# A change to a kernel

A Trainium2 kernel in raw Bass. Each change is traced through the code before it is run; then its result is given, and at the end why.

## The inputs

From the reference program:

~~~python
kernel_name = 'mk_vit_tower_cls_d2_tok_img512_r4_559c61'
~~~

The reference program's inputs, by name, type and shape:

~~~text
x: float32 [8, 32, 32, 29]
cls_tok: float32 [1, 1, 128]
L0_tok_W: float32 [29, 128]
L0_attn_Wq: float32 [128, 512]
L0_attn_Wk: float32 [128, 512]
L0_attn_Wv: float32 [128, 1024]
L0_attn_Wo: float32 [1024, 128]
L0_attn_bo: float32 [128]
L0_attn_gamma: float32 [128]
L0_attn_beta: float32 [128]
L0_ffn_W_q: float32 [128, 1024]
L0_ffn_keys: float32 [8, 64, 2, 64]
L0_ffn_down_embed: float32 [16384, 128]
L0_ffn_up_embed: float32 [16384, 128]
L1_attn_kernel: float32 [3, 128, 128]
L1_ffn_r_w1: float32 [128, 32]
L1_ffn_r_b1: float32 [32]
L1_ffn_r_w2: float32 [32, 3]
L1_ffn_r_b2: float32 [3]
L1_ffn_wq0: float32 [128, 128]
L1_ffn_wk0: float32 [128, 128]
L1_ffn_wv0: float32 [128, 128]
L1_ffn_wo0: float32 [128, 128]
L1_ffn_wq1: float32 [128, 128]
L1_ffn_wk1: float32 [128, 64]
L1_ffn_wv1: float32 [128, 64]
L1_ffn_wo1: float32 [128, 128]
L1_ffn_wq2: float32 [128, 128]
L1_ffn_wk2: float32 [128, 16]
L1_ffn_wv2: float32 [128, 16]
L1_ffn_wo2: float32 [128, 128]
~~~

## The kernel

This version passes the check below. Parts that the changes do not touch are left out, as marked.

~~~python
import math
from contextlib import ExitStack
import numpy as np
import concourse.bass as bass
from concourse import mybir
FP32 = mybir.dt.float32
I32 = mybir.dt.int32
FR = mybir.dt.float32r
ALU = mybir.AluOpType
ACT = mybir.ActivationFunctionType
AX = mybir.AxisListType.X
ds = bass.ds
B = 8
SEQ = 1025
F = 29
D = 128
H0, K0 = 8, 64
NE_HEADS, NKEYS, DKEY, TOPK = 8, 64, 64, 16
H1, K1 = 8, 16
KV_OPTS = (8, 4, 1)
RH = D // 4
T = 114
NT = 9
SP = T * NT
CH = 342
NC = SP // CH
LAST = SEQ - (NT - 1) * T
BANK = 512
RUN = [TOPK // (i + 1) for i in range(TOPK)]
START = [sum(RUN[:i]) for i in range(TOPK)]
NCAND = sum(RUN)
SINGLES = next(i for i in range(TOPK) if RUN[i] == 1)
REMOVED = -3.0e38
TH = NT * NE_HEADS
UNITS = H0 * NT
CHUNKS = H0 * NC
RANK0 = 2048
LN_EPS = 1e-5
POST_EPS = 1e-6
MASKED = -1.0e9
def lookahead_jobs():
    jobs = [(-1, 0, kind, 0, c) for kind in "qkv" for c in range(NC)]
    for s in range(UNITS + 10):
        head, r = s // NT, s % NT
        if s >= 9 and (s - 9) % 3 == 0 and (s - 9) // 3 < CHUNKS:
            jobs.append((s, 0, "o", (s - 9) // 3 // NC, (s - 9) // 3))
        if head + 1 < H0:
            if r % 3 != 0:
                n = 2 * (r // 3) + r % 3 - 1
                jobs.append((s, 0, "qk"[n // 3], head + 1, n % 3))
            if r in (6, 7, 8):
                jobs.append((s, 1, "v", head + 1, r - 6))
    return jobs
JOBS = lookahead_jobs()
def jobs_at(slot, place):
    return [i for i, job in enumerate(JOBS) if job[:2] == (slot, place)]
def splits_before(i):
    return sum(job[2] != "o" for job in JOBS[:i])
def splits_through(kind, head):
    return splits_before(max(i for i, job in enumerate(JOBS) if job[2:4] == (kind, head))) + 1
def job_bank(i):
    return i % 8 if i < 3 * NC else 7
def vit_kernel(nc, x, cls_tok, W, Wq, Wk, Wv, Wo, bo, gamma, beta, W_q, keys, down, up, qkv,
               r_w1, r_b1, r_w2, r_b2, wq, wk, wv, wo, pe, out):
    ctx = ExitStack()
    with ctx:
        def sb(name, shape, dt=FP32):
            return ctx.enter_context(nc.sbuf_tensor(name, shape, dt))
        def signal(name):
            return ctx.enter_context(nc.semaphore(name))
        ps = ctx.enter_context(nc.psum_tensor("ps", [128, 8 * BANK], FP32))
        def banks(first, n, p, w):
            return ps[0:p, first * BANK:(first + n) * BANK].rearrange("p (n w) -> p n w", n=n)[:, :, 0:w]
        ident = sb("ident", [128, 128])
        sum_row = sb("sum_row", [128, 128])
        marks = sb("marks", [128, 3, 2, K1])
        mark = sb("mark", [128, 3])
        q_sign = sb("q_sign", [128, 1])
        k_sign = sb("k_sign", [128, 1])
        ones1 = sb("ones1", [1, 128])
        rank_i = sb("rank_i", [T, NT], I32)
        rank = sb("rank", [T, NT])
        base = sb("base", [T, NT, D])
        w_tok = sb("w_tok", [F, D])
        w_q0 = sb("w_q0", [D, H0, 2 * K0])
        w_k0 = sb("w_k0", [D, H0, 2 * K0])
# ... lines 87 to 106 left out
        h = sb("h", [T, NT, D])
        h_new = sb("h_new", [T, NT, D])
        xn = sb("xn", [T, NT, D])
        xnT = sb("xnT", [D, SP])
        y = sb("y", [T, NT, D])
# ... lines 112 to 122 left out
        WIDE = 17424
        arena_words = WIDE + 2 * NT * CH + 4
        arena = nc.lookup_mloc(sb("arena", [128, arena_words])).addr
        def place(name, word, shape, dt=FP32):
            word = (word + 7) // 8 * 8
            words = (math.prod(shape[1:]) + 7) // 8 * 8
            assert word + words <= arena_words
            return nc.alloc_sbuf_tensor_at(name, shape, dt, offset=arena + 4 * word), word + words
        big, o = place("big", 0, [128, WIDE])
        q_parts, o = place("q_parts", 0, [128, 2, SP], FR)
# ... lines 133 to 156 left out
        hexp, o = place("hexp", o, [T, NT, NCAND])
        top, o = place("top", free_later, [T, 2, 2, NE_HEADS, TOPK])
        simw, o = place("simw", o, [T, 2 * NE_HEADS, NKEYS])
        cand, o = place("cand", o, [T, 2, NE_HEADS, NCAND])
        left, o = place("left", o, [T, 2, NE_HEADS, NCAND])
        prob, o = place("prob", o, [T, 4, NE_HEADS, NCAND])
        best, o = place("best", o, [T, 2, NE_HEADS, TOPK])
        wexp, o = place("wexp", o, [T, NT, NCAND])
        wexpT = stage[0:NCAND, 0:SP]
        max_high = sb("max_high", [T, UNITS], FR)
        loaded = signal("loaded")
        cls_loaded = signal("cls_loaded")
        pool_setup = signal("pool_setup")
        dve_setup = signal("dve_setup")
        setup_T = signal("setup_T")
        setup_copied = signal("setup_copied")
        setup_sim = signal("setup_sim")
        setup_done = signal("setup_done")
        go_pool, go_act, go_dve, go_pe = (signal("go_" + e) for e in ("pool", "act", "dve", "pe"))
        x_loaded = signal("x_loaded")
        stored = signal("stored")
        xT_ps = signal("xT_ps")
        xT_ready = signal("xT_ready")
        tok_ready = signal("tok_ready")
        STAGES = ("first", "lookup", "second", "last")
        xn_ready = [signal(f"xn_ready_{stage_}") for stage_ in STAGES]
        xnT_ps = [signal(f"xnT_ps_{stage_}") for stage_ in STAGES]
        xnT_ready = [signal(f"xnT_ready_{stage_}") for stage_ in STAGES]
        job_ps = signal("job_ps")
        high_done = signal("high_done")
        rest_done = signal("rest_done")
        score_ps = signal("score_ps")
        score_sb = signal("score_sb")
        masked = signal("masked")
        prob_ready = signal("prob_ready")
        probT_ps = signal("probT_ps")
        probT_high = signal("probT_high")
        probT_sb = signal("probT_sb")
        pv_done = signal("pv_done")
        oT_ready = signal("oT_ready")
        oproj_done = signal("oproj_done")
        y_added = signal("y_added")
        sim_ps = signal("sim_ps")
        sim_read = signal("sim_read")
        top_ready = signal("top_ready")
        cand_ready = signal("cand_ready")
        marked = signal("marked")
        weighed = signal("weighed")
        wsum_ready = signal("wsum_ready")
# ... lines 206 to 247 left out
        QUADS = 2 * NC * NT
        LOOK_STEP = QUADS // NT
# ... lines 250 to 261 left out
        NLOAD = [0]
        block = ctx.enter_context(nc.Block())
        def end_round(eng, go):
            eng.drain().then_inc(arrived, 1)
            eng.wait_ge(go, 1)
            eng.sem_clear(go)
        @block.sync
        def _(sp):
            def load(dst, src):
                NLOAD[0] += 16
                sp.dma_start(dst, src).then_inc(loaded, 16)
            sp.dma_start(base[:], pe.rearrange("(t p) d -> p t d", p=T)).then_inc(cls_loaded, 16)
            load(w_tok[:], W)
            for twice in range(2):
# ... lines 276 to 307 left out
            sp.wait_ge(cls_loaded, 16)
            sp.dma_start(base[0:1, 0, :], cls_tok[0, :, :]).then_inc(cls_loaded, 16)
            xs = x.rearrange("b h w f -> b (h w) f")
            def load_image(b):
                xb = xs[ds(b, 1), :, :].rearrange("b s f -> (b s) f")
                sp.dma_start(xin[1:T, 0, :], xb[0:T - 1, :]).then_inc(x_loaded, 16)
                sp.dma_start(xin[:, 1:NT - 1, :], xb[T - 1:T * (NT - 1) - 1, :]
                             .rearrange("(t p) f -> p t f", p=T)).then_inc(x_loaded, 16)
                sp.dma_start(xin[0:LAST, NT - 1, :], xb[T * (NT - 1) - 1:SEQ - 1, :]).then_inc(x_loaded, 16)
            def finish(b):
                sp.wait_ge(round_done, 1)
                ob = out[ds(b, 1), :, :].rearrange("b s d -> (b s) d")
                sp.dma_start(ob[0:T * (NT - 1), :].rearrange("(t p) d -> p t d", p=T),
                             y[:, 0:NT - 1, :]).then_inc(stored, 16)
                sp.dma_start(ob[T * (NT - 1):SEQ, :], y[0:LAST, NT - 1, :]).then_inc(stored, 16)
            def next_round():
                sp.wait_ge(arrived, 4)
                sp.sem_clear(range(in_round[0].num, in_round[-1].num + 1))
                for go in (go_pool, go_act, go_dve, go_pe):
                    sp.sem_inc(go, 1)
# ... lines 328 to 349 left out
        NL = NLOAD[0]
        @block.gpsimd
        def _(pool):
# ... lines 353 to 361 left out
            nc.gpsimd.affine_select(out=ident[:], in_=ident[:], compare_op=ALU.not_equal, fill=1.0,
                                    base=0, pattern=[[-1, 128]], channel_multiplier=1)
            nc.gpsimd.affine_select(out=sum_row[:].rearrange("p (j c) -> p j c", c=32),
                                    in_=sum_row[:].rearrange("p (j c) -> p j c", c=32),
                                    compare_op=ALU.not_equal, fill=1.0, base=-K1,
                                    pattern=[[-32, 4], [0, 32]], channel_multiplier=1)
            for n, (first, width) in enumerate(((2 * K1, K1), (K1, K1), (3 * K1, 2))):
                nc.gpsimd.affine_select(out=marks[:, n, :, 0:width], in_=marks[:, n, :, 0:width],
                                        compare_op=ALU.not_equal, fill=1.0, base=-first,
                                        pattern=[[-64, 2], [-1, width]], channel_multiplier=1)
            nc.gpsimd.iota(rank_i[:], pattern=[[-T, NT]], base=RANK0,
                           channel_multiplier=-1).then_inc(pool_setup, 1)
            def one_round(new, old):
                done = [0]
                def link(ins):
                    done[0] += 1
                    ins.then_inc(pool_seq, 1)
                    pool.wait_ge(pool_seq, done[0])
                if old:
                    for k in range(2):
                        pool.wait_ge(rs_part, k + 1)
                        nc.gpsimd.partition_all_reduce(small[0:T, 4 + k:5 + k], small[0:T, 2 + k:3 + k], T,
                                                       bass.bass_isa.ReduceOp.max).then_inc(rs_all, 1)
                    pool.wait_ge(xn_ready[3], 1)
                    nc.gpsimd.memset(v2, 0.0)
                    nc.gpsimd.memset(mpad[:], 0.0).then_inc(pads_zero, 1)
                    pool.wait_ge(pads_zero, 1)
                    nc.gpsimd.memset(v2[:, :, :, K1:K1 + 1], 1.0).then_inc(pads_zero, 1)
                for t in range(NT + 2 if new else 0):
                    if t < NT:
                        pool.wait_ge(top_ready, t + 1)
                        sums, logits = cand[:, t % 2, :, :], prob[:, t % 4, :, :]
                        sx, sy = top[:, t % 2, 0, :, :], top[:, t % 2, 1, :, :]
                        for i in range(SINGLES):
                            n = RUN[i]
                            nc.gpsimd.tensor_tensor(sums[:, :, START[i]:START[i] + n],
                                                    sx[:, :, i:i + 1].broadcast_to([T, NE_HEADS, n]),
                                                    sy[:, :, 0:n], ALU.add)
                        n = TOPK - SINGLES
                        nc.gpsimd.tensor_tensor(sums[:, :, START[SINGLES]:NCAND], sx[:, :, SINGLES:TOPK],
                                                sy[:, :, 0:1].broadcast_to([T, NE_HEADS, n]),
                                                ALU.add).then_inc(cand_ready, 1)
                        pool.wait_ge(cand_ready, t + 1)
                        nc.gpsimd.tensor_tensor(logits, sums, sums[:, :, 0:1].broadcast_to([T, NE_HEADS, NCAND]),
# ... lines 406 to 409 left out
                        pool.wait_ge(cexp_done, u + 1)
                        marks_, w = left[:, u % 2, :, :], prob[:, u % 4, :, :]
                        link(nc.gpsimd.tensor_scalar(marks_, marks_, REMOVED, None, ALU.is_equal))
                        nc.gpsimd.tensor_tensor(w, w, marks_, ALU.mult).then_inc(weighed, 1)
                    u = t - 2
                    if 0 <= u < NT:
                        pool.wait_ge(wsum_ready, u + 1)
                        w = prob[:, u % 4, :, :]
                        over = rrec[:, NE_HEADS * u:NE_HEADS * (u + 1)].rearrange("p (g a) -> p g a", a=1)
                        nc.gpsimd.tensor_tensor(w, w, over.broadcast_to([T, NE_HEADS, NCAND]),
                                                ALU.mult).then_inc(wnorm_ready, 1)
                end_round(pool, go_pool)
            one_round(True, False)
            with pool.Fori(1, B) as b:
                one_round(True, True)
            one_round(False, True)
        @block.scalar
        def _(act):
            def copy(dst, src):
                return nc.scalar.activation(dst, src, ACT.Copy)
            def one_round(new, old):
                def normed_T(k):
                    act.wait_ge(xnT_ps[k], 1)
                    copy((xnT_look if k == 1 else xnT)[:].rearrange("p (c w) -> p c w", c=NC),
                         banks(0, 3, D, CH)).then_inc(xnT_ready[k], 1)
                def patches(n):
                    act.wait_ge(xT_ps, n)
                    copy(xinT[:].rearrange("p (c w) -> p c w", c=NC), banks(0, 3, F, CH)).then_inc(xT_ready, 1)
                def result_chunk(gc):
                    g, c = gc // NC, gc % NC
                    act.wait_ge(pv3_quad, (gc + 1) * NT)
                    copy(o2T[:, g, CH * c:CH * (c + 1)], ps[:, 4 * BANK:4 * BANK + CH]).then_inc(o3_sb, 1)
                def look_exp(t):
                    act.wait_ge(logit_ready, t + 1)
                    nc.scalar.activation(prob[:, t % 4, :, :], prob[:, t % 4, :, :], ACT.Exp).then_inc(cexp_done, 1)
                def look_hidden():
                    act.wait_ge(hexp_ps, 1)
                    nc.scalar.activation(hexp[:], ps[0:T, 7 * BANK:7 * BANK + NT * NCAND].rearrange(
                        "p (t c) -> p t c", t=NT), ACT.Gelu).then_inc(gelu_done, 1)
                def first_half():
                    if not old:
                        patches(1)
                    normed_T(0)
                    def high_part(i):
                        _, _, kind, head, c = JOBS[i]
                        act.wait_ge(job_ps, splits_before(i) + 1)
                        bank = ps[:, job_bank(i) * BANK:(job_bank(i) + 1) * BANK]
                        if kind == "v":
                            copy(v_high[:, head % 2, 3 * c:3 * c + 3, :].rearrange("p t d -> p (t d)"),
                                 bank[0:T, 0:3 * D]).then_inc(high_done, 1)
                        else:
                            dst = q_parts if kind == "q" else k_high
                            copy(dst[:, head % 2, CH * c:CH * (c + 1)], bank[:, 0:CH]).then_inc(high_done, 1)
                    for i in jobs_at(-1, 0):
                        high_part(i)
                    for s in range(UNITS + 10):
                        if s < UNITS:
# ... lines 467 to 469 left out
                            copy(ring[:, s % 3, :].rearrange("p (c w) -> p c w", c=NC),
                                 banks(0, 3, T, CH)).then_inc(score_sb, 1)
                        for i in jobs_at(s, 0):
                            if JOBS[i][2] != "o":
# ... lines 474 to 489 left out
                        if 0 <= u < UNITS:
# ... lines 491 to 495 left out
                            copy(dst[:, :, :, T * j:T * (j + 1)],
                                 banks(3, 3, T, CH).rearrange("p i (k q) -> p i k q", k=3)).then_inc(probT_high, 1)
                def second_half():
                    normed_T(2)
                    act.wait_ge(q1_ps, 1)
                    nc.scalar.activation(q1T.rearrange("p (c w) -> p c w", c=NC), banks(0, 3, D, CH),
                                         ACT.Copy, scale=0.125).then_inc(q1_act, 1)
                    for s in range(NT + 1):
# ... lines 504 to 511 left out
                        if u >= 0:
# ... lines 513 to 515 left out
                            copy(pt1[:, u % 2, :, :].rearrange("p (i k) q -> p i (k q)", i=NC),
                                 banks(3, 3, T, CH)).then_inc(p1T_sb, 1)
                    if new:
                        normed_T(1)
# ... lines 520 to 525 left out
                    for i in range(8):
# ... lines 527 to 530 left out
                        if i % 2 == 0:
                            copy(dst, banks(0, 3, D, CH)).then_inc(q2_act, 1)
                        else:
                            nc.scalar.activation(dst, banks(3, 3, D, CH), ACT.Identity,
                                                 bias=mark[:, 2:3], scale=1.0).then_inc(q2_act, 1)
                if new:
                    first_half()
                if old:
                    second_half()
                else:
                    normed_T(1)
                    look_hidden()
                for m in range(QUADS + LOOK_STEP):
                    if old and m < QUADS:
                        kk = LAST if m % NT == NT - 1 else T
                        for n in (2 * m, 2 * m + 1):
                            act.wait_ge(s3_ps, n + 1)
                            if n >= 4:
                                act.wait_ge(pv3_quad, n // 2 - 1)
                            nc.scalar.activation(p2[0:kk, n % 4, :, :], banks(2 * (n % 2), 2, kk, CH),
                                                 ACT.Exp).then_inc(p3_ready, 1)
                    if old and m > 0 and m % NT == 0 and m <= QUADS:
                        result_chunk(m // NT - 1)
                    if new and m > LOOK_STEP and m % LOOK_STEP == 2:
                        look_exp(m // LOOK_STEP - 1)
                if new:
                    patches(1 if old else 2)
                    act.wait_ge(wexpT_ps, 1)
                    copy(wexpT.rearrange("p (c w) -> p c w", c=NC), banks(3, 3, NCAND, CH)).then_inc(wexpT_sb, 1)
                end_round(act, go_act)
            one_round(True, False)
# ... lines 562 to 565 left out
        def _(dve):
# ... lines 567 to 582 left out
            def one_round(new, old):
                done = [0]
                def link(ins):
                    done[0] += 1
                    ins.then_inc(dve_seq, 1)
                    dve.wait_ge(dve_seq, done[0])
                def stats_of(src):
                    for t in range(NT):
                        last = nc.vector.bn_stats(stats[:, t, :], src[:, t, :])
                    link(last)
                def rstd(eps):
                    for t in range(NT):
                        last = nc.vector.bn_aggr(mv[:, t, :], stats[:, t, :])
                    link(last)
                    r, a, c, v = (rst[:, i, :] for i in range(4))
                    link(nc.vector.tensor_scalar_add(v, mv[:, :, 1], eps))
                    link(nc.vector.tensor_scalar(r.bitcast(I32), v.bitcast(I32), -0.5, 1597463007.0,
                                                 ALU.mult, ALU.add))
                    for _ in range(3):
                        link(nc.vector.tensor_tensor(a, r, r, ALU.mult))
                        link(nc.vector.scalar_tensor_tensor(c, a, -0.5, v, ALU.mult, ALU.mult))
                        link(nc.vector.scalar_tensor_tensor(r, c, 1.5, r, ALU.add, ALU.mult))
                def rstd_of(src, eps):
                    stats_of(src)
                    rstd(eps)
                def normalise(dst, src):
                    for t in range(NT):
                        last = nc.vector.tensor_scalar(dst[:, t, :], src[:, t, :], mv[:, t, 0:1],
                                                       rst[:, 0, t:t + 1], ALU.subtract, ALU.mult)
                    return last
                def over_tiles(v):
                    return v[:].rearrange("p (a n) -> p a n", a=1).broadcast_to([T, NT, D])
                def wide(v):
                    return v[:].rearrange("p (c j) d -> p c (j d)", c=NC)
                def row_max(first, dst):
                    return nc.vector.tensor_reduce(dst, ps[0:T, first:first + SEQ], axis=AX, op=ALU.max, negate=True)
                def y_free():
                    dve.wait_ge(stored, 32)
                    dve.sem_clear(stored)
                def first_half():
                    if not old:
                        dve.wait_ge(tok_ready, 1)
                    dve.wait_ge(cls_loaded, 32)
                    link(nc.vector.tensor_tensor(wide(h_new), banks(0, 3, T, 3 * D), wide(base), ALU.add))
                    rstd_of(h_new, LN_EPS)
                    normalise(xn, h_new).then_inc(xn_ready[0], 1)
                    dve.wait_ge(xn_ready[0], 1)
                    if old:
                        y_free()
                    nc.vector.tensor_tensor(y[:], xn[:], over_tiles(bo_t), ALU.add)
                    def rest(i):
                        _, _, kind, head, c = JOBS[i]
                        dve.wait_ge(high_done, splits_before(i) + 1)
                        bank = ps[:, job_bank(i) * BANK:(job_bank(i) + 1) * BANK]
                        if kind == "v":
                            src = v_high[:, head % 2, 3 * c:3 * c + 3, :].rearrange("p t d -> p (t d)")
                            dst = v_rest[:, head % 2, 3 * c:3 * c + 3, :].rearrange("p t d -> p (t d)")
                            whole = bank[0:T, 0:3 * D]
                        else:
                            part = slice(CH * c, CH * (c + 1))
                            rows = slice(K0, 2 * K0) if kind == "q" else slice(0, 2 * K0)
                            src = (q_parts if kind == "q" else k_high)[rows, head % 2, part]
                            dst = (q_parts if kind == "q" else k_rest)[rows, head % 2, part]
                            whole = bank[rows, 0:CH]
                        nc.vector.tensor_tensor(dst, whole, src.bitcast(FP32), ALU.subtract).then_inc(rest_done, 1)
                    for i in jobs_at(-1, 0):
                        rest(i)
                    for s in range(UNITS + 10):
                        for i in jobs_at(s, 0):
                            if JOBS[i][2] != "o":
                                rest(i)
                        c = (s - 9) // 3
                        if (s - 9) % 3 == 0 and 0 <= c < CHUNKS:
                            link(nc.vector.reciprocal(rrec[:, 3 * c:3 * c + 3], rowsum[:, 3 * c:3 * c + 3]))
                            dve.wait_ge(oproj_done, c + 1)
                            for j in range(3):
                                t = (3 * c + j) % NT
                                last = nc.vector.scalar_tensor_tensor(
                                    y[:, t, :], ps[0:T, 7 * BANK + j * D:7 * BANK + (j + 1) * D],
                                    rrec[:, 3 * c + j:3 * c + j + 1], y[:, t, :], ALU.mult, ALU.add)
                            last.then_inc(y_added, 1)
                        if s < UNITS:
# ... lines 665 to 669 left out
                            nc.vector.tensor_tensor_reduce(
                                out=mring[:, s % 3, 0:SEQ], in0=ring[:, s % 3, 0:SEQ], in1=mring[:, s % 3, 0:SEQ],
                                scale=-1.0 / math.sqrt(K0), scalar=3.0e38, op0=ALU.add, op1=ALU.min,
                                accum_out=rowmax[:, s:s + 1]).then_inc(masked, 1)
                        for i in jobs_at(s, 1):
                            rest(i)
                        u = s - 2
                        if 0 <= u < UNITS:
# ... lines 678 to 682 left out
                            nc.vector.tensor_tensor(dst[part],
                                                    banks(3, 3, T, CH).rearrange("p i (k q) -> p i k q", k=3),
                                                    high[part], ALU.subtract).then_inc(probT_sb, 1)
                        if old and s == UNITS:
                            stats_of(h)
                        elif old and s == UNITS + 1:
                            rstd(LN_EPS)
                        elif old and s == UNITS + 2:
                            normalise(xn, h).then_inc(xn_ready[2], 1)
                result_parts = (
                    lambda: (dve.wait_ge(y_added, CHUNKS), stats_of(y)),
                    lambda: rstd(POST_EPS),
                    lambda: link(normalise(y, y)),
                    lambda: (link(nc.vector.tensor_tensor(y[:], y[:], over_tiles(gamma_t), ALU.mult)),
                             link(nc.vector.tensor_tensor(y[:], y[:], over_tiles(beta_t), ALU.add))),
                    lambda: link(nc.vector.tensor_tensor(h_new[:], h_new[:], y[:], ALU.add)),
                    lambda: stats_of(h_new),
                    lambda: rstd(LN_EPS),
                    lambda: normalise(xn, h_new).then_inc(xn_ready[1], 1))
                def second_half():
                    if not new:
                        rstd_of(h, LN_EPS)
                        normalise(xn, h).then_inc(xn_ready[2], 1)
                    dve.wait_ge(q1_ps, 2)
                    nc.vector.tensor_copy(k1T.rearrange("p (c w) -> p c w", c=NC), banks(3, 3, D, CH)).then_inc(q1_dve, 1)
                    dve.wait_ge(q1_dve, 1)
                    nc.vector.reduce_sum(small[:, 6:7], k1T[:, 0:SEQ], axis=AX).then_inc(ksum_ready, 1)
                    dve.wait_ge(q1_ps, 3)
                    nc.vector.tensor_copy(v1.rearrange("p (c j) d -> p c (j d)", c=NC),
                                          banks(0, 3, T, 3 * D)).then_inc(q1_dve, 1)
                    dve.wait_ge(rs_ps, 1)
                    rs, eq = small[0:T, 20:20 + NT], small[0:T, 30:30 + NT]
# ... lines 715 to 720 left out
                    for s in range(NT + 2):
# ... lines 722 to 735 left out
                        if 0 <= u < NT:
# ... lines 737 to 739 left out
                            nc.vector.scalar_tensor_tensor(
                                h[:, u, :], ps[0:T, (6 + u % 2) * BANK:(6 + u % 2) * BANK + D], rrec[:, u:u + 1],
                                h[:, u, :], ALU.mult, ALU.add).then_inc(o1_read, 1)
                        if new and 0 <= u < len(result_parts):
                            if u == len(result_parts) - 1:
                                dve.wait_ge(xnT_ps[2], 1)
                            result_parts[u]()
                    dve.wait_ge(o1_read, NT)
                    rstd_of(h, LN_EPS)
                    if new:
                        dve.wait_ge(xnT_ps[1], 1)
                    normalise(xn, h).then_inc(xn_ready[3], 1)
                    dve.wait_ge(xnT_ready[3], 1)
                    link(nc.vector.reduce_sum(small[:, 8:9], xnT[:, 0:SEQ], axis=AX))
                    nc.vector.tensor_scalar(small[:, 9:10], small[:, 8:9], 1.0 / SEQ, None, ALU.mult).then_inc(mean_ready, 1)
                    dve.wait_ge(r1_ps, 1)
                    nc.vector.tensor_scalar(small[0:RH, 10:11], ps[0:RH, 6 * BANK:6 * BANK + 1], rb1[:], 0.0,
                                            ALU.add, ALU.max).then_inc(r1_ready, 1)
                    dve.wait_ge(r2_ps, 1)
                    lg, ex, oh = small[0:1, 13:16], small[0:1, 16:19], small[0:1, 50:53]
# ... lines 760 to 770 left out
                    nc.vector.tensor_scalar(oh[:, 2:3], small[0:1, 55:56], -1.0, 1.0, ALU.mult,
                                            ALU.add).then_inc(onehot, 1)
                    dve.wait_ge(onehot_ps, 1)
                    link(nc.vector.tensor_copy(small[:, 57:60], ps[:, 6 * BANK:6 * BANK + 3]))
                    def choose(dst, parts):
                        link(nc.vector.tensor_scalar(dst, parts[0], small[:, 57:58], None, ALU.mult))
                        for i in (1, 2):
                            link(nc.vector.scalar_tensor_tensor(dst, parts[i], small[:, 57 + i:58 + i], dst,
                                                                ALU.mult, ALU.add))
# ... lines 780 to 787 left out
                    for i in range(8):
                        dve.wait_ge(q2_act, i + 1)
                        dst = (q4 if i % 2 == 0 else k4)[:, i // 2, :].rearrange("p (c w) -> p c w", c=NC)
                        nc.vector.scalar_tensor_tensor(
                            dst, qk_high[:, i % 2, :].bitcast(FP32).rearrange("p (c w) -> p c w", c=NC),
                            (q_sign if i % 2 == 0 else k_sign)[:], banks(3 * (i % 2), 3, D, CH),
                            ALU.mult, ALU.add).then_inc(q2_dve, 1)
                    dve.wait_ge(pads_zero, 2)
                    dve.wait_ge(q2_ps, 9)
# ... lines 797 to 810 left out
                    for g in range(4):
                        dve.wait_ge(mT_ps, g + 1)
                        nc.vector.tensor_tensor(q4[:, g, :].rearrange("p (c w) -> p c w", c=NC),
                                                banks(3 * (g % 2), 3, D, CH),
                                                q4[:, g, :].bitcast(FP32).rearrange("p (c w) -> p c w", c=NC),
                                                ALU.add).then_inc(q2_shift, 1)
                def best_of_sides(t):
                    dve.wait_ge(sim_ps, t + 1)
# ... lines 819 to 830 left out
                def mark_best(t):
                    dve.wait_ge(cand_ready, t + 1)
                    for half in range(2):
                        src = (cand if half == 0 else left)[:, t % 2, :, :]
                        places = slice(8 * half, 8 * half + 8)
                        for g in range(NE_HEADS):
# ... lines 837 to 844 left out
                def weight_sums(t):
                    g = slice(NE_HEADS * t, NE_HEADS * (t + 1))
                    dve.wait_ge(weighed, t + 1)
                    link(nc.vector.reduce_sum(rowsum[:, g], prob[:, t % 4, :, :], axis=AX))
                    nc.vector.reciprocal(rrec[:, g], rowsum[:, g]).then_inc(wsum_ready, 1)
                def over_heads(t):
                    dve.wait_ge(wnorm_ready, t + 1)
                    return nc.vector.reduce_sum(wexp[:, t, :], prob[:, t % 4, :, :].rearrange("p h c -> p c h"),
                                                axis=AX)
                def normalise_chunk(n):
                    g, c = n // NC, n % NC
                    dve.wait_ge(sum_ps, n + 1)
                    recip = stage[:, SP:SP + CH]
                    link(nc.vector.reciprocal(recip, ps[:, 5 * BANK:5 * BANK + CH]))
                    nc.vector.tensor_tensor(o2T[:, g, CH * c:CH * (c + 1)], o2T[:, g, CH * c:CH * (c + 1)],
                                            recip, ALU.mult).then_inc(o3_norm, 1)
                if new:
                    first_half()
                else:
                    y_free()
                if old:
                    second_half()
                else:
                    for part in result_parts:
                        part()
                chunks = 0
                for t in range(NT + 3):
                    if new:
                        if t < NT:
                            best_of_sides(t)
                        if 0 <= t - 1 < NT:
                            mark_best(t - 1)
                        if 0 <= t - 2 < NT:
                            weight_sums(t - 2)
                        if t - 3 >= 0:
                            last = over_heads(t - 3)
                    while old and chunks < 2 * NC and (NT * (chunks + 1) + LOOK_STEP - 1) // LOOK_STEP <= t:
                        normalise_chunk(chunks)
                        chunks += 1
                if new:
                    link(last)
                    dve.wait_ge(gelu_done, 1)
                    nc.vector.tensor_tensor(wexp[:], wexp[:], hexp[:], ALU.mult).then_inc(wexp_ready, 1)
                if old:
                    dve.wait_ge(y2_ps, 1)
                    nc.vector.tensor_tensor(wide(y), banks(3, 3, T, 3 * D), wide(h), ALU.add).then_inc(round_done, 1)
                if new:
                    dve.wait_ge(eout_ps, 1)
                    nc.vector.tensor_tensor(wide(h), banks(3, 3, T, 3 * D), wide(h_new), ALU.add)
                end_round(dve, go_dve)
            one_round(True, False)
            with dve.Fori(1, B) as b:
                one_round(True, True)
            one_round(False, True)
        @block.tensor
        def _(pe_):
            def mm(out_, lhsT, rhs, start=True, stop=True):
                return nc.tensor.matmul(out_, lhsT, rhs, start=start, stop=stop)
            pe_.wait_ge(pool_setup, 2)
            pe_.wait_ge(loaded, NL)
            for hh in range(NE_HEADS):
                nc.tensor.transpose(ps[:, hh * 128:(hh + 1) * 128], big[:, hh * 128:(hh + 1) * 128], ident[:])
                nc.tensor.transpose(ps[:, 1024 + hh * 64:1024 + (hh + 1) * 64],
                                    stage[0:NKEYS, hh * 128:(hh + 1) * 128], ident[0:NKEYS, 0:NKEYS])
            nc.tensor.transpose(ps[:, 1536:1536 + NCAND], stage[0:NCAND, 1024:1152],
                                ident[0:NCAND, 0:NCAND]).then_inc(setup_T, 1)
            pe_.wait_ge(setup_copied, 1)
            for hh in range(NE_HEADS):
                for s in range(2):
                    r = slice(64 * s, 64 * s + 64)
                    last = mm(ps[:, (4 + s) * BANK + hh * 64:(4 + s) * BANK + (hh + 1) * 64],
                              big[r, 2048 + hh * 128:2048 + (hh + 1) * 128], big[r, 3072 + hh * 64:3072 + (hh + 1) * 64])
            last.then_inc(setup_sim, 1)
            pe_.wait_ge(setup_done, 1)
            def one_round(new, old):
                def three_chunks(first, lhsT, rhs):
                    for c in range(NC):
                        last = mm(ps[0:lhsT.shape[1], (first + c) * BANK:(first + c) * BANK + CH], lhsT,
                                  rhs[:, CH * c:CH * (c + 1)])
                    return last
                def tokens_T(src, width, first=0):
                    for t in range(NT):
                        at = (first + t // 3) * BANK + (t % 3) * T
                        last = nc.tensor.transpose(ps[0:width, at:at + T], src[:, t, :], ident[0:T, 0:T])
                    return last
                def by_token(first, xT_, rhs):
                    for t in range(NT):
                        at = (first + t // 3) * BANK + (t % 3) * D
                        last = mm(ps[0:T, at:at + D], xT_[:, T * t:T * (t + 1)], rhs)
                    return last
                def normed_T(k):
                    pe_.wait_ge(xn_ready[k], 1)
                    tokens_T(xn, D).then_inc(xnT_ps[k], 1)
                    pe_.wait_ge(xnT_ready[k], 1)
                def patches(n):
                    pe_.wait_ge(x_loaded, 48)
                    pe_.sem_clear(x_loaded)
                    tokens_T(xin, F).then_inc(xT_ps, 1)
                    pe_.wait_ge(xT_ready, n)
                    by_token(0, xinT, w_tok[:]).then_inc(tok_ready, 1)
                def first_half():
                    if not old:
                        patches(1)
                    normed_T(0)
                    def job(i):
                        _, _, kind, head, c = JOBS[i]
                        if kind == "o":
                            pe_.wait_ge(oT_ready, c + 1)
                        before = i - 8 if i < 3 * NC else i - 1
                        if before >= 0:
                            if JOBS[before][2] == "o":
                                pe_.wait_ge(y_added, JOBS[before][4] + 1)
                            else:
                                pe_.wait_ge(rest_done, splits_before(before) + 1)
                        bank = ps[:, job_bank(i) * BANK:(job_bank(i) + 1) * BANK]
                        for j in range(3 if kind in "ov" else 0):
                            dst = bank[0:T, j * D:(j + 1) * D]
                            if kind == "v":
                                t = 3 * c + j
                                last = mm(dst, xnT[:, T * t:T * (t + 1)], w_v0[:, D * head:D * (head + 1)])
                            else:
                                last = mm(dst, oT[:, c % 2, T * j:T * (j + 1)], w_o0[:, head, :])
                        if kind in "qk":
                            w = w_q0 if kind == "q" else w_k0
                            last = mm(bank[:, 0:CH], w[:, head, :], xnT[:, CH * c:CH * (c + 1)])
                        last.then_inc(oproj_done if kind == "o" else job_ps, 1)
                    for i in jobs_at(-1, 0):
                        job(i)
                    pe_.wait_ge(rest_done, 3 * NC)
                    for s in range(UNITS + 10):
                        if s < UNITS:
                            head, t = s // NT, s % NT
                            if s >= 1:
                                pe_.wait_ge(score_sb, s)
                            if t == 0 and head:
                                pe_.wait_ge(rest_done, splits_through("k", head))
                            for n, k_part in enumerate((k_high, k_rest)):
                                for c in range(NC):
                                    last = mm(ps[0:T, c * BANK:c * BANK + CH], q_parts[:, head % 2, T * t:T * (t + 1)],
                                              k_part[:, head % 2, CH * c:CH * (c + 1)], start=(n == 0), stop=(n == 1))
                            last.then_inc(score_ps, 1)
                        for i in jobs_at(s, 0):
                            job(i)
                        c, j = (s - 6) // 3, (s - 6) % 3
                        if 0 <= c < CHUNKS:
                            if j == 0:
                                pe_.wait_ge(probT_sb, 3 * c + 3)
                                if c >= 1:
                                    pe_.wait_ge(oT_ready, c)
                                if c % NC == 0:
                                    pe_.wait_ge(rest_done, splits_through("v", c // NC))
                            par = (c // NC) % 2
                            for kt in range(3 * j, 3 * j + 3):
# ... lines 998 to 1099 left out
                def values(m):
                    gc, kt = m // NT, m % NT
                    kk = LAST if kt == NT - 1 else T
                    pe_.wait_ge(p3_ready, 2 * m + 2)
                    if kt == 0 and gc >= 1:
                        pe_.wait_ge(o3_sb, gc)
                    for j in range(4):
                        last = mm(ps[32 * j:32 * j + 32, 4 * BANK:4 * BANK + CH],
                                  v2[0:kk, kt, 4 * (gc // NC) + j, :], p2[0:kk, 2 * (m % 2) + j // 2, j % 2, :],
                                  start=(kt == 0), stop=(kt == NT - 1))
                    last.then_inc(pv3_quad, 1)
                def sums(gc):
                    g, c = gc // NC, gc % NC
                    pe_.wait_ge(o3_sb, gc + 1)
                    if gc >= 1:
                        pe_.wait_ge(o3_norm, gc)
                    mm(ps[:, 5 * BANK:5 * BANK + CH], sum_row[:], o2T[:, g, CH * c:CH * (c + 1)]).then_inc(sum_ps, 1)
                def look_hidden():
                    for t in range(NT):
                        at = 7 * BANK + t * NCAND
                        last = mm(ps[0:T, at:at + NCAND], xnT_look[:, T * t:T * (t + 1)], w_down[:])
                    last.then_inc(hexp_ps, 1)
                def similarities(t):
                    if t >= 1:
                        pe_.wait_ge(sim_read, t)
                    else:
                        pe_.wait_ge(gelu_done, 1)
                    for n in range(2):
                        at = (6 + n) * BANK
                        last = mm(ps[0:T, at:at + BANK], xnT_look[:, T * t:T * (t + 1)],
                                  w_sim[:, n * BANK:(n + 1) * BANK])
                    last.then_inc(sim_ps, 1)
# ... lines 1132 to 1174 left out
                if new:
                    pe_.wait_ge(wexp_ready, 1)
                    if old:
                        pe_.wait_ge(round_done, 1)
                    tokens_T(wexp, NCAND, 3).then_inc(wexpT_ps, 1)
                    pe_.wait_ge(wexpT_sb, 1)
                    by_token(3, wexpT, w_up[:]).then_inc(eout_ps, 1)
# ... lines 1182 to 1186 left out
_INS = ['x', 'cls_tok', 'L0_tok_W', 'L0_attn_Wq', 'L0_attn_Wk', 'L0_attn_Wv', 'L0_attn_Wo', 'L0_attn_bo',
# ... lines 1188 to 1191 left out
def position_table():
    position = np.arange(2 * (SEQ - 1), dtype=np.float32)[:, None]
    div_term = np.exp(np.arange(0, D, 2, dtype=np.float32) * (-math.log(10000.0) / D))
    pe = np.zeros((2 * (SEQ - 1), D), dtype=np.float32)
    pe[:, 0::2] = np.sin(position * div_term)
    pe[:, 1::2] = np.cos(position * div_term)
    table = np.zeros((SP, D), np.float32)
    table[1:SEQ] = pe[:SEQ - 1]
    return table
def kernel(**inputs):
# ... lines 1202 to 1205 left out
    for name in _INS + ['position_table']:
        a = position_table() if name == 'position_table' else np.ascontiguousarray(inputs[name])
        arrays[f"in_{name}"] = a
        aps[name] = nc.dram_tensor(f"in_{name}", a.shape, mybir.dt.from_np(a.dtype), kind="ExternalInput").ap()
    out = nc.dram_tensor("out", (B, SEQ, D), FP32, kind="ExternalOutput").ap()
# ... lines 1211 to 1217 left out
~~~

## The check

Each version is built for the chip and then run in the instruction-level simulator with its race detector on. The run must end, and the outputs must be finite and agree with the reference within bounds. A version can fail by a data race, a semaphore race, a deadlock, NaN or inf, wrong values, a read of memory that it has not written, or a refusal by the build. The simulator fills memory that was never written with NaN and refuses most reads of bytes that still belong to an earlier tile.

## Change 1, to the kernel above

~~~diff
--- before.py
+++ after.py
@@ -39,11 +39,13 @@
 POST_EPS = 1e-6
 MASKED = -1.0e9
 def lookahead_jobs():
-    jobs = [(-1, 0, kind, 0, c) for kind in "qkv" for c in range(NC)]
+    jobs = [(-1, 0, kind, 0, c) for kind in "qk" for c in range(NC)]
     for s in range(UNITS + 10):
         head, r = s // NT, s % NT
         if s >= 9 and (s - 9) % 3 == 0 and (s - 9) // 3 < CHUNKS:
             jobs.append((s, 0, "o", (s - 9) // 3 // NC, (s - 9) // 3))
+        if s < NC:
+            jobs.append((s, 1, "v", 0, s))
         if head + 1 < H0:
             if r % 3 != 0:
                 n = 2 * (r // 3) + r % 3 - 1
@@ -59,7 +61,7 @@
 def splits_through(kind, head):
     return splits_before(max(i for i, job in enumerate(JOBS) if job[2:4] == (kind, head))) + 1
 def job_bank(i):
-    return i % 8 if i < 3 * NC else 7
+    return i if i < 2 * NC else 7
 def vit_kernel(nc, x, cls_tok, W, Wq, Wk, Wv, Wo, bo, gamma, beta, W_q, keys, down, up, qkv,
                r_w1, r_b1, r_w2, r_b2, wq, wk, wv, wo, pe, out):
     ctx = ExitStack()
@@ -178,6 +180,7 @@
         xT_ps = signal("xT_ps")
         xT_ready = signal("xT_ready")
         tok_ready = signal("tok_ready")
+        tok_read = signal("tok_read")
         STAGES = ("first", "lookup", "second", "last")
         xn_ready = [signal(f"xn_ready_{stage_}") for stage_ in STAGES]
         xnT_ps = [signal(f"xnT_ps_{stage_}") for stage_ in STAGES]
@@ -431,7 +434,7 @@
                 def normed_T(k):
                     act.wait_ge(xnT_ps[k], 1)
                     copy((xnT_look if k == 1 else xnT)[:].rearrange("p (c w) -> p c w", c=NC),
-                         banks(0, 3, D, CH)).then_inc(xnT_ready[k], 1)
+                         banks(0 if k else 3, 3, D, CH)).then_inc(xnT_ready[k], 1)
                 def patches(n):
                     act.wait_ge(xT_ps, n)
                     copy(xinT[:].rearrange("p (c w) -> p c w", c=NC), banks(0, 3, F, CH)).then_inc(xT_ready, 1)
@@ -623,12 +626,14 @@
                     if not old:
                         dve.wait_ge(tok_ready, 1)
                     dve.wait_ge(cls_loaded, 32)
-                    link(nc.vector.tensor_tensor(wide(h_new), banks(0, 3, T, 3 * D), wide(base), ALU.add))
-                    rstd_of(h_new, LN_EPS)
-                    normalise(xn, h_new).then_inc(xn_ready[0], 1)
-                    dve.wait_ge(xn_ready[0], 1)
+                    nc.vector.tensor_tensor(wide(h_new), banks(0, 3, T, 3 * D), wide(base), ALU.add).then_inc(tok_read, 1)
                     if old:
                         y_free()
+                    else:
+                        dve.wait_ge(tok_read, 1)
+                        rstd_of(h_new, LN_EPS)
+                        normalise(xn, h_new).then_inc(xn_ready[0], 1)
+                        dve.wait_ge(xn_ready[0], 1)
                     nc.vector.tensor_tensor(y[:], xn[:], over_tiles(bo_t), ALU.add)
                     def rest(i):
                         _, _, kind, head, c = JOBS[i]
@@ -885,10 +890,16 @@
                     link(last)
                     dve.wait_ge(gelu_done, 1)
                     nc.vector.tensor_tensor(wexp[:], wexp[:], hexp[:], ALU.mult).then_inc(wexp_ready, 1)
+                    dve.wait_ge(tok_ready, 1 if old else 2)
+                    dve.wait_ge(xnT_ps[3 if old else 1], 1)
+                    link(nc.vector.tensor_tensor(wide(xn), banks(0, 3, T, 3 * D), wide(base), ALU.add))
+                    stats_of(xn)
                 if old:
                     dve.wait_ge(y2_ps, 1)
                     nc.vector.tensor_tensor(wide(y), banks(3, 3, T, 3 * D), wide(h), ALU.add).then_inc(round_done, 1)
                 if new:
+                    rstd(LN_EPS)
+                    normalise(xn, xn)
                     dve.wait_ge(eout_ps, 1)
                     nc.vector.tensor_tensor(wide(h), banks(3, 3, T, 3 * D), wide(h_new), ALU.add)
                 end_round(dve, go_dve)
@@ -933,8 +944,9 @@
                         last = mm(ps[0:T, at:at + D], xT_[:, T * t:T * (t + 1)], rhs)
                     return last
                 def normed_T(k):
-                    pe_.wait_ge(xn_ready[k], 1)
-                    tokens_T(xn, D).then_inc(xnT_ps[k], 1)
+                    if k or not old:
+                        pe_.wait_ge(xn_ready[k], 1)
+                    tokens_T(xn, D, 0 if k else 3).then_inc(xnT_ps[k], 1)
                     pe_.wait_ge(xnT_ready[k], 1)
                 def patches(n):
                     pe_.wait_ge(x_loaded, 48)
@@ -946,12 +958,13 @@
                     if not old:
                         patches(1)
                     normed_T(0)
+                    pe_.wait_ge(tok_read, 1)
                     def job(i):
                         _, _, kind, head, c = JOBS[i]
                         if kind == "o":
                             pe_.wait_ge(oT_ready, c + 1)
-                        before = i - 8 if i < 3 * NC else i - 1
-                        if before >= 0:
+                        before = i - 1
+                        if before >= 2 * NC:
                             if JOBS[before][2] == "o":
                                 pe_.wait_ge(y_added, JOBS[before][4] + 1)
                             else:
@@ -970,7 +983,7 @@
                         last.then_inc(oproj_done if kind == "o" else job_ps, 1)
                     for i in jobs_at(-1, 0):
                         job(i)
-                    pe_.wait_ge(rest_done, 3 * NC)
+                    pe_.wait_ge(rest_done, 2 * NC)
                     for s in range(UNITS + 10):
                         if s < UNITS:
                             head, t = s // NT, s % NT
~~~

### Trace

1. Hunks in the diff's order.
   - `lookahead_jobs`: head 0's three "v" jobs leave slot -1 and become `(s, 1, "v", 0, s)` for s = 0, 1, 2, appended before the "qk" job of the same slot.
   - `job_bank`: i for i < 6, else bank 7.
   - New semaphore `tok_read`.
   - ACT `normed_T`: stage 0 reads banks 3-5, the others banks 0-2.
   - DVE `first_half`: the `h_new` add now increments `tok_read`. Statistics and `xn` are computed there only when not `old`.
   - DVE tail: `wide(xn)` from banks 0-2 plus `base`, then stats, `rstd`, and in-place `normalise(xn, xn)`.
   - PE `normed_T`: no `xn_ready[0]` wait in old rounds, and the stage 0 transposes go to banks 3-5.
   - PE `first_half`: wait on `tok_read`, `before = i - 1`, guard `before >= 2 * NC`, and `rest_done` 6 instead of 9.

2. Constants: SP = 1026, CH = 342, NC = 3, UNITS = 72, H0 = 8, NT = 9. Slot -1 now holds jobs 0-5 (q0, q1, q2, k0, k1, k2) in banks 0-5, each 342 words wide and inside one bank.

3. Does stage 0 in banks 3-5 clash with the token sums in banks 0-2? In round 0 PE runs `patches(1)` into banks 0-2, and DVE adds them into `h_new` and increments `tok_read`. DVE then waits on `tok_read` and produces `xn`. PE transposes into banks 3-5 after `xn_ready[0]`, ACT copies from banks 3-5, and PE waits on `xnT_ready[0]`. Setup used banks 3 to 5 as well, but PE passed `pe_.wait_ge(setup_done, 1)`. Both sides use the same banks. It closes there for round 0.

4. Can jobs 0-2 overwrite banks 0-2 while DVE still reads them? `pe_.wait_ge(tok_read, 1)` stands before the first job. Jobs 3-5 overwrite banks 3-5 after ACT's copy, ordered by `xnT_ready[0]`. Both close.

5. Do later rounds find `xn` complete? The tail writes `xn` after `xnT_ps[3 if old else 1]`, so its last transpose is complete. The link covers the add and `stats_of` links the stats. `rstd` links `rst`, and `end_round` drains before `arrived`. PE starts the next round after `go`. The y2 add between `stats_of(xn)` and `rstd` touches neither `stats` nor `mv`. Banks 0-2 survive, because the printed PE work after that point uses `tokens_T(wexp, NCAND, 3)` and `by_token(3, ...)`, banks 3-5. The PE lines with the late `patches` call are left out. ACT's order (`patches`, then `wexpT_ps`) implies that it precedes `wexp_ready`.

6. Is `tok_read` cleared each round? The clear covers `range(in_round[0].num, in_round[-1].num + 1)`, and `tok_read` is declared between `tok_ready` and `xn_ready`. The list `in_round` is defined in left-out lines, so nothing is concluded about it.

7. The job list by hand after index 5.
   - s = 0: r = 0, so there is no qk job. Index 6 = `(0, 1, "v", 0, 0)`.
   - s = 1: the new line appends index 7 = `(1, 1, "v", 0, 1)`. Then r = 1 and n = 0 + 1 - 1 = 0, giving index 8 = `(1, 0, "q", 1, 0)`.
   - s = 2: index 9 = `(2, 1, "v", 0, 2)`. Then n = 1, giving index 10 = `(2, 0, "q", 1, 1)`.

   In the passing code the only place-1 job of a slot was appended after the place-0 job, so index order equalled execution order. At s = 1 and s = 2 the place-1 job now has the lower index.

8. Does execution follow the index? PE's slot body runs the scores, then `for i in jobs_at(s, 0): job(i)`. No place-1 call is printed before that loop, and those lines are contiguous. DVE runs `jobs_at(s, 0)` early in the slot and `jobs_at(s, 1)` later. Place 1 on PE can therefore only lie in the left-out lines after place 0. Slot 1 executes job 8 first, then job 7.

9. PE at slot 0: `jobs_at(0, 0)` is empty. Job 6 has before = 5, below 6, so it needs no wait. It writes bank 7, which nothing else uses in the first half up to there. The ACT and DVE splits of job 6 bring `rest_done` to 7.

10. PE at slot 1, `job(8)`: before = 7, which is at least 6, and `JOBS[7][2]` is "v". The wait is therefore `rest_done >= splits_before(7) + 1`. `splits_before(7)` counts indices 0-6, none "o", so it is 7, and the wait is for 8.

11. Who can bring `rest_done` from 7 to 8? Only `rest(i)` increments it. The splits of jobs 0-6 give exactly 7. DVE at slot 1 runs `rest(8)`, which waits `high_done >= splits_before(8) + 1 = 9`. ACT at slot 1 runs `high_part(8)`, which waits `job_ps >= 9`. `job_ps` stands at 7, because PE has issued jobs 0-6. Job 7 would raise it to 8, but it lies after job 8 in PE's stream, and job 8 would raise it only after its own wait. PE waits on DVE, DVE on ACT, and ACT on PE.

12. Could another path free PE? Job 7 belongs to slot 1 only, so slot 0's place-1 call cannot issue it. PE runs its own program in order, and a matmul behind an unmet wait cannot be issued. Job 10 at slot 2 has the same fault: it would wait for job 9's split (`rest_done` 10) before job 9 is issued.

13. Does anything fail before this point? Round 0 needs only steps 3, 4 and 9 up to slot 1. The `rest_done` wait of 6 matches six split jobs. The score of unit 0 uses banks 0-2, whose jobs have been split. The moved head-0 values are first consumed at slot 6, behind `splits_through("v", 0)`, later than the stall. The printed lines show no earlier race.

14. Forecast: in round 0, at slot 1, PE is expected to stop at `rest_done >= 8`, a value that only a job queued behind that wait can bring. The cycle follows from the program order of three engines and holds on every schedule. The tail's `xn` work is never reached. The expected first failure is a deadlock.

Verdict before the run: it deadlocks (chance of passing: 2 in 100).

### Result

The version deadlocked.

~~~text
DeadlockException: Deadlock detected!
simulate(): machine quiescent with 73 timeline(s) still parked — deadlock:
  core 0 I-198: parked on SemWait { wait: SyncWait { sync_type: semaphore, id: 114, ant_name: Some("xT_ps"), wait_mode: sem_ge_imm, wait_value: Some(2), wait_reg: None }, receive_overhead_ns: 0 }
  core 0 I-311: parked on SemWait { wait: SyncWait { sync_type: semaphore, id: 146, ant_name: Some("top_ready"), wait_mode: sem_ge_imm, wait_value: Some(1), wait_reg: None }, receive_overhead_ns: 35 }
  core 0 I-3153: parked on SemWait { wait: SyncWait { sync_type: semaphore, id: 131, ant_name: Some("high_done"), wait_mode: sem_ge_imm, wait_value: Some(9), wait_reg: None }, receive_overhead_ns: 7 }
[cut]
~~~

## Trying a fix

Steps 7 to 11 found this fault. I-3153, parked on high_done at 9, is the vector engine's rest(8) of step 11; the tensor line is cut. The repair must number each slot's place-0 job before its place-1 job, so the append moves; slots 1 and 2 both need it.

~~~diff
--- before.py
+++ after.py
@@ -45,10 +45,11 @@
         if s >= 9 and (s - 9) % 3 == 0 and (s - 9) // 3 < CHUNKS:
             jobs.append((s, 0, "o", (s - 9) // 3 // NC, (s - 9) // 3))
-        if s < NC:
-            jobs.append((s, 1, "v", 0, s))
         if head + 1 < H0:
             if r % 3 != 0:
                 n = 2 * (r // 3) + r % 3 - 1
                 jobs.append((s, 0, "qk"[n // 3], head + 1, n % 3))
+        if s < NC:
+            jobs.append((s, 1, "v", 0, s))
+        if head + 1 < H0:
             if r in (6, 7, 8):
                 jobs.append((s, 1, "v", head + 1, r - 6))
~~~

Slot 1 becomes job 7 for q and job 8 for v, slot 2 jobs 9 and 10, so each wait names a split of an already issued job. Counts and banks stay the same. The remaining risk is in left-out lines: place 1 on the tensor and scalar engines must run in slots 0 to 2, and the clear must cover tok_read. The tail's early xn has not yet run either. Passing is likely. Chance of passing: 84 in 100.

The patched version passed the check.

The pass confirms the new order and, on the check, the rest of the change as the left-out lines stand: the early `xn`, stage 0 in banks 3-5 and the clearing of `tok_read`. No run tested those hunks alone, and the patched version was not run on a chip. The patch cures the fault. It adds no wait and gives up nothing: head 0's value jobs stay in slots 0 to 2 at place 1.

## Why change 1 failed

The rule comes from the code: `job(i)` takes its predecessor and its split counts from the index in `JOBS`, so index order must equal execution order. Before the change, a slot with both places had its place-1 job appended last, and head 0's value jobs were all in slot -1 at place 0, which kept the two orders equal.

A chip would hang too: each engine runs its own stream, and the Trainium skill's page on debugging hangs names unsatisfiable semaphore waits as a cause. A chip was not run.

The trace in hindsight. The forecast of the trace was right, and steps 7 to 11 decided it. Step 8 inferred where PE's place-1 call lies from left-out lines, though the printed loop order excludes an earlier place. Step 5 also leaned on left-out lines for the late `patches` call, and step 6 left the clearing of `tok_read` open. The patched version keeps both unchanged and passes, which settles them for the check only. Step 10's wait is a sound one once the predecessor has been issued, so the guard and `before = i - 1` could stay.

To carry over. When jobs are added to a list whose indices set semaphore thresholds and predecessors, enumerate the slots that gain jobs and check that each engine executes them in index order, especially where one slot holds jobs for two places.
